# A change to a kernel

A Trainium2 kernel in raw Bass. Each change is traced through the code before it is run; then its result is given, and at the end why.

## The inputs

From the reference program:

~~~python
kernel_name = 'mk_conv_preact_d2_conv_nchw128_9fb589'
~~~

The reference program's inputs, by name, type and shape:

~~~text
x: float32 [16, 128, 48, 48]
L0_conv_p5_w: float32 [1, 128, 48, 48]
L0_conv_w6: float32 [128, 128]
L0_conv_w8: float32 [64, 1, 1, 5]
L0_conv_w10: float32 [128, 192]
L1_conv_dw_w: float32 [128, 1, 7, 7]
L1_conv_dw_b: float32 [128]
L1_conv_ln_g: float32 [128]
L1_conv_ln_b: float32 [128]
L1_conv_w1: float32 [512, 128]
L1_conv_b1: float32 [512]
L1_conv_w2: float32 [128, 512]
L1_conv_b2: float32 [128]
L1_conv_ls: float32 [128]
~~~

## The kernel

This version passes the check below. Parts that the changes do not touch are left out, as marked.

~~~python
from contextlib import ExitStack
import concourse.bass as bass
from concourse import mybir
F32 = mybir.dt.float32
BF16 = mybir.dt.bfloat16
ALU = mybir.AluOpType
ACT = mybir.ActivationFunctionType
AX_X = mybir.AxisListType.X
def build(nc, x, p5_w, w6t, w8, w10t, dw_rev, dw_b, ln_g, ln_b, w1t, b1, w2t, b2, ls, ident_in, gmat_in, edge_in, out):
    N, C, HW = x.shape
    W = H = 48
    P = 128
    GI = 8
    NG = N // GI
    XS = 3
    CH = 384
    NCH = HW // CH
    NT = HW // P
    HID = w1t.shape[1]
    NJ = HID // P
    HALF, HALO = W // 2, 3
    PW = HALF + 2 * HALO
    TR = 4
    TP = TR * PW
# ... lines 25 to 29 left out
    TAPS_H, TAPS_W = 3, 5
    NTAP = TAPS_H * TAPS_W
    EDGE = 3 * (TAPS_W // 2)
    NS = 3
    TROW = NS * NTAP
    TROWS = TROW + TROW + 2 * NTAP
    TAP_SETS = ((0, NS), (TROW, NS), (2 * TROW, 2))
    NR = NT + 1
    RL = 4 * TP
# ... lines 39 to 43 left out
    ST = SR // TR
    SP_ = SR * HALF
    GN_EPS, LN_EPS = 1e-5, 1e-5
    SCALE = -1.0 / (float(C) ** 0.5 * float(HW) ** 0.5)
    assert PW * KC + KC <= TP and SP_ == CH and 2 * SP_ * NK == HW
    t1pad = nc.dram_tensor("t1pad", (1 + NS * NR, P), BF16, kind="Internal")
    rvec = nc.dram_tensor("rvec", (C, RL), F32, kind="Internal")
    x1_dram = nc.dram_tensor("x1_dram", (N, C, HW), F32, kind="Internal").ap()
    with ExitStack() as ctx:
        def sb(name, shape, dtype=F32):
            return ctx.enter_context(nc.sbuf_tensor(name, shape, dtype))
        def sem(name):
            return ctx.enter_context(nc.semaphore(name))
        tiles = sb("tiles", [TP, C, TG])
        xin = sb("xin", [P, XS * HW])
        xn = sb("xn", [P, HW])
        t5 = sb("t5", [P, HW])
        p5 = sb("p5", [P, HW])
        xT = sb("xT", [P, HW])
        t5T = sb("t5T", [P, HW])
        xpad = sb("xpad", [P, 2, H, PW])
        shared = sb("shared", [P, UC * TB])
        ident = sb("ident", [P, P])
        gmat = sb("gmat", [P, P])
        w6s = sb("w6s", [P, P])
        wcT = sb("wcT", [TROWS, P], BF16)
        w1s = sb("w1s", [P, HID])
        w2s = sb("w2s", [P, NJ, P])
        dwb = sb("dwb", [TP, C])
        vecs = sb("vecs", [P, 12])
        m_sb = sb("m_sb", [P, P])
        g_sb = sb("g_sb", [P, P])
        gi_sb = sb("gi_sb", [P, P])
        t1 = sb("t1", [P, NT])
        t1s = sb("t1s", [P, NS, NR], BF16)
        t1rest = sb("t1rest", [P, NT])
        t1row = sb("t1row", [NS * NR, P], BF16)
        ident_b = sb("ident_b", [P, P], BF16)
# ... lines 82 to 88 stand in the diff
        lnmv = sb("lnmv", [TP, 2 * ST, 2])
        lnr = sb("lnr", [TP, 2, 2 * ST])
        minus_half = sb("minus_half", [P, 2 * ST])
        ps = ctx.enter_context(nc.psum_tensor("ps", [P, 8, 512], F32))
        taps = shared[0:TROWS, 0:HW // 2].bitcast(BF16)
        normed = shared[0:TP, 0:2 * ST * C].rearrange("p (t c) -> p t c", c=C)
        zT = shared[:, 2 * ST * C:2 * ST * C + 2 * SP_].rearrange("p (h q) -> p h q", h=2)
        hid = xT[:, 0:4 * SP_].rearrange("p (b q) -> p b q", b=2)
        mlp = xT[:, 4 * SP_:6 * SP_]
        x1c = t5T[:, :].rearrange("p (k q) -> p k q", k=NK)
        g_col, b_col, b2_col, ls_col, lsb2_col = (vecs[:, i:i + 1] for i in range(5))
        b1_cols = vecs[:, 5:5 + NJ]
        dws = t5[:, 0:K * K]
        spread = t5[:, 64:64 + RL]
        w8s = t5[0:C // 2, 1000:1000 + TAPS_W]
        w10s = xT[0:C // 2, 0:TAPS_H * P].rearrange("c (k o) -> c k o", k=TAPS_H)
        wc_sb = t5[:, 1100:1100 + NTAP]
        wc_part = t5[:, 1200:1200 + 24].bitcast(BF16).rearrange("o (s t) -> o s t", s=NS)
        wc_rest = t5[:, 1232:1232 + NTAP]
        wc_rows = t5[:, 1300:1300 + TROWS]
        zero_frame = t5[0:1 + NS * NR, 1500:1500 + P // 2].bitcast(BF16)
        consts_loaded = sem("consts_loaded")
        prep = sem("prep")
        prep_pe = sem("prep_pe")
        wc_split = sem("wc_split")
# ... lines 114 to 123 stand in the diff
        t1_ready, t1T_psum, t1row_ready = sem("t1_ready"), sem("t1T_psum"), sem("t1row_ready")
        t1_whole, t1_high, t1_left, t1_mid = sem("t1_whole"), sem("t1_high"), sem("t1_left"), sem("t1_mid")
        t1_stored, taps_loaded = sem("t1_stored"), sem("taps_loaded")
        taps_ready = sem("taps_ready")
        t5T_psum, t5T_ready = sem("t5T_psum"), sem("t5T_ready")
        t11_psum, t12_ready = sem("t11_psum"), sem("t12_ready")
        m_psum, m_ready = sem("m_psum"), sem("m_ready")
        g_psum, gs_ready, g_ready = sem("g_psum"), sem("gs_ready"), sem("g_ready")
        kept_ready = sem("kept_ready")
        cst_psum, cst_ready = sem("cst_psum"), sem("cst_ready")
        x1_psum, x1_ready = sem("x1_psum"), sem("x1_ready")
        x1_stored = sem("x1_stored")
        xpad_ready = sem("xpad_ready")
        tile_psum, tile_ready = sem("tile_psum"), sem("tile_ready")
        toep_loaded = [sem("toep_loaded0"), sem("toep_loaded1")]
        conv_psum = sem("conv_psum")
        even_free, odd_free = sem("even_free"), sem("odd_free")
        ln_part, ln_aggr, ln_var_eps, ln_rstd, ln_ready = sem("ln_part"), sem("ln_aggr"), sem("ln_var_eps"), sem("ln_rstd"), sem("ln_ready")
        normed_ready, z_psum, z_ready = sem("normed_ready"), sem("z_psum"), sem("z_ready")
        h_psum, h_ready = sem("h_psum"), sem("h_ready")
        y_psum, y_ready = sem("y_psum"), sem("y_ready")
        x1c_loaded = [sem(f"x1c_loaded{k}") for k in range(NK)]
        sum_ready = sem("sum_ready")
        out_stored = [sem(f"out_stored{k}") for k in range(NK)]
        E = mybir.EngineType
        passed = {e: sem(f"passed_{n}") for e, n in ((E.SP, "sync"), (E.PE, "tensor"), (E.Activation, "scalar"), (E.DVE, "vector"))}
        N_CONST = 16
        block = ctx.enter_context(nc.Block())
        def wait_apart(eng, *waits):
            for s, count in waits:
                eng.wait_ge(s, count)
            eng.sem_inc(passed[eng.engine], 1)
        def slot(n):
            return (n % XS) * HW
        @block.sync
        def _(sp):
            def const(dst, src):
                sp.dma_start(dst, src).then_inc(consts_loaded, 16)
            sp.dma_start(xin[:, 0:HW], x[0]).then_inc(x_loaded, 16)
# ... lines 163 to 166 left out
            const(gmat[:, :], gmat_in)
# ... lines 168 to 172 left out
            const(dwb[:, :], bass.AP(dw_b.tensor, 0, [[0, TP], [1, C]]))
# ... lines 174 to 178 left out
            for n in range(1, XS):
                sp.wait_ge(x_loaded, 16 * n)
                sp.dma_start(xin[:, n * HW:(n + 1) * HW], x[n]).then_inc(x_loaded, 16)
            def load_x(n):
                sp.wait_ge(x_loaded, 16 * n)
                sp.dma_start(xin[:, bass.ds(slot(n), HW)], x[bass.ds(n % N, 1)].rearrange("a p q -> p (a q)")).then_inc(x_loaded, 16)
            def t1_round_trip(n):
                sp.wait_ge(t1row_ready, n + 1)
                sp.dma_start(bass.AP(t1pad, P, [[P, NS * NR], [1, P]]), t1row[:, :]).then_inc(t1_stored, 16)
                sp.wait_ge(t1_stored, 16 * (n + 1))
                for first, parts in TAP_SETS:
                    for k in range(TAPS_H):
                        rows = parts * TAPS_W
                        sp.dma_start(taps[first + k * rows:first + (k + 1) * rows],
                                     bass.AP(t1pad, P + (2 * k - 2) * W - EDGE, [[NR * P, parts], [3, TAPS_W], [1, HW]])).then_inc(taps_loaded, 16)
            def store_x1(n):
                sp.wait_ge(x1_ready, NCH * n + NCH)
                sp.dma_start(x1_dram[bass.ds(n, 1)].rearrange("a p q -> p (a q)"), xin[:, bass.ds(slot(n), HW)]).then_inc(x1_stored, 16)
            def load_toeplitz(it, g, h):
                src = bass.AP(rvec, (it * UC + h * QC) * RL + 1, [[1, TP], [RL, QC], [1, TB]])
                sp.dma_start(shared[0:TP, h * QC * TB:(h + 1) * QC * TB].rearrange("p (c j) -> p c j", c=QC), src).then_inc(toep_loaded[h], 16)
            with sp.Fori(0, NG) as g:
                def free_slot(n):
                    sp.wait_ge(x1_stored, 16 * n + 16)
                    sp.wait_ge(xpad_ready, 2 * n + 2)
# ... lines 204 to 206 left out
                with sp.Fori(1, GI - 2) as i:
# ... lines 208 to 226 left out
                with sp.Fori(1, C // UC) as it:
# ... lines 228 to 231 left out
                def load_x1c(n, k):
                    sp.dma_start(x1c[:, k, :], x1_dram[bass.ds(n, 1), :, 2 * SP_ * k:2 * SP_ * (k + 1)].rearrange("a p q -> p (a q)")).then_inc(x1c_loaded[k], 16)
                def store_out(n, k):
                    sp.wait_ge(sum_ready, NK * n + k + 2)
                    sp.dma_start(out[bass.ds(n, 1), :, 2 * SP_ * k:2 * SP_ * (k + 1)].rearrange("a p q -> p (a q)"), x1c[:, k, :]).then_inc(out_stored[k], 16)
                for k in range(NK):
                    load_x1c(g * GI, k)
                with sp.Fori(0, GI - 1) as i:
                    for k in range(NK):
                        store_out(g * GI + i, k)
                        sp.wait_ge(out_stored[k], 16 * (g * GI + i) + 16)
                        load_x1c(g * GI + i + 1, k)
                for k in range(NK):
                    store_out(g * GI + GI - 1, k)
                wait_apart(sp, *((out_stored[k], 16 * GI * (g + 1)) for k in range(NK)))
        @block.tensor
        def _(pe):
            mm = nc.tensor.matmul
            pe.wait_ge(consts_loaded, 16 * N_CONST)
            for k in range(TAPS_H):
                last = mm(ps[:, 7, TAPS_W * k:TAPS_W * (k + 1)], w10s[:, k, :], w8s, start=True, stop=True)
            last.then_inc(prep_pe, 1)
# ... lines 254 to 264 stand in the diff
                        pe.wait_ge(xn_ready, 2 * n + (1 if k == 0 else 2))
                    if k >= 2:
                        pe.wait_ge(xT_ready, NCH * n + k - 1)
                    for j in range(3):
                        q = (3 * k + j) * P
                        last = nc.tensor.transpose(ps[:, k % 2, j * P:(j + 1) * P], xn[:, q:q + P], ident[:, :])
                    last.then_inc(xT_psum, 1)
            def t1T(n):
                pe.wait_ge(t1_ready, n + 1)
                mm(ps[0:NS * NR, 7, 0:P], t1s[:, :, :].rearrange("p s r -> p (s r)"), ident_b[:, :], start=True, stop=True).then_inc(t1T_psum, 1)
            def t5T_chunk(n, k, after_x1):
                if k == 0:
                    pe.wait_ge(t5_ready, n + 1)
                if k < 2 and after_x1:
                    pe.wait_ge(x1_ready, NCH * (n - 1) + NCH - 1 + k)
                if k >= 2:
                    pe.wait_ge(t5T_ready, NCH * n + k - 1)
                for j in range(3):
                    q = (3 * k + j) * P
                    last = nc.tensor.transpose(ps[:, 2 + k % 2, j * P:(j + 1) * P], t5[:, q:q + P], ident[:, :])
                last.then_inc(t5T_psum, 1)
            def t11_chunk(n, k):
# ... lines 287 to 290 left out
                for j in range(3):
                    q = (3 * k + j) * P
                    last = mm(ps[:, 4 + k % 2, j * P:(j + 1) * P], taps[:, q:q + P], wcT[:, :], start=True, stop=True)
                last.then_inc(t11_psum, 1)
            def m_chunk(n, k):
                pe.wait_ge(t5T_ready, NCH * n + k + 1)
                pe.wait_ge(t12_ready, NCH * n + k + 1)
                for j in range(3):
                    q = (3 * k + j) * P
                    last = mm(ps[:, 6, 0:P], t5T[:, q:q + P], xT[:, q:q + P], start=(k == 0 and j == 0), stop=(k == NCH - 1 and j == 2))
                if k == NCH - 1:
                    last.then_inc(m_psum, 1)
            def x1_chunk(n, k):
                if k == 0:
                    pe.wait_ge(g_ready, n + 1)
                if k >= 2:
                    pe.wait_ge(x1_ready, NCH * n + k - 1)
                mm(ps[:, 2 + k % 2, 0:CH], gi_sb[:, :], xin[:, bass.ds(slot(n) + k * CH, CH)], start=True, stop=True).then_inc(x1_psum, 1)
            def tile_chunk(n, k):
                if k in (0, NCH // 2):
                    pe.wait_ge(xpad_ready, 2 * n + (1 if k == 0 else 2))
                if k >= 2:
                    pe.wait_ge(tile_ready, NCH * n + k - 1)
                for j in range(4):
                    t = 4 * k + j
                    r = TR * (TH - 1 - t % TH)
# ... lines 317 to 379 stand in the diff
                            pe.wait_ge(toep_loaded[u // QC], 16 * (g * (C // UC) + it) + 16)
                        pe.wait_ge((even_free, odd_free)[u % 2], (g * (C // UC) + it) * (UC // 2) + u // 2 + 1)
                        T = shared[0:TP, u * TB:(u + 1) * TB]
                        o = ps[0:TP, u, 0:TG].rearrange("p (s t) -> p s t", t=TH)
                        r = tiles[:, bass.ds(it * UC + u, 1), :].rearrange("p a (s t) -> p (a s) t", t=TH)
                        mm(o, T[:, TP:2 * TP], r, start=True, stop=False)
                        mm(o[:, :, 0:TH - 1], T[:, 0:TP], r[:, :, 1:TH], start=False, stop=False)
                        mm(o[:, :, 1:TH], T[:, 2 * TP:3 * TP], r[:, :, 0:TH - 1], start=False, stop=True).then_inc(conv_psum, 1)
                wait_apart(pe, (even_free, (g + 1) * (C // 2) + UC // 2), (odd_free, (g + 1) * (C // 2) + UC // 2))
                def z_tiles(s):
                    pe.wait_ge(normed_ready, s + 1)
                    for h in range(2):
                        for t in range(ST):
                            last = nc.tensor.transpose(ps[:, h, t * TP:(t + 1) * TP], normed[:, h * ST + t, :], ident[0:TP, 0:TP])
                    last.then_inc(z_psum, 1)
                def up(s, j):
# ... lines 396 to 399 left out
                    for h in range(2):
                        last = mm(ps[:, 2 + 2 * (j % 2) + h, 0:SP_], w1s[:, j * P:(j + 1) * P], zT[:, h, :], start=True, stop=True)
                    last.then_inc(h_psum, 1)
                def down(s, j):
                    pe.wait_ge(h_ready, NJ * s + j + 1)
                    for h in range(2):
                        last = mm(ps[:, 6 + h, 0:SP_], w2s[:, j, :], hid[:, j % 2, h * SP_:(h + 1) * SP_], start=(j == 0), stop=(j == NJ - 1))
                    if j == NJ - 1:
                        last.then_inc(y_psum, 1)
                def step(s, more):
# ... lines 410 to 421 left out
                with pe.Fori(0, GI - 1) as i:
                    for k in range(NK):
                        step(NK * (n0 + i) + k, True)
                for k in range(NK):
                    step(NK * (n0 + GI - 1) + k, k < NK - 1)
                pe.wait_ge(y_ready, NK * (n0 + GI) + 1)
        @block.gpsimd
        def _(pool):
            pool.wait_ge(prep, 6)
            pool.dma_start(bass.AP(rvec, 0, [[RL, C], [1, RL]]), spread).then_inc(rvec_stored, 16)
            pool.dma_start(bass.AP(t1pad, 0, [[P, 1 + NS * NR], [1, P]]), zero_frame).then_inc(frame_stored, 16)
# ... lines 433 to 443 stand in the diff
                rows = taps.rearrange("t (r w) -> t r w", w=W)
                for side in range(2):
                    cols = rows[:, :, side * (W - EDGE):side * (W - EDGE) + EDGE]
                    last = nc.gpsimd.tensor_tensor(cols, cols, edge[:, side * EDGE:(side + 1) * EDGE].unsqueeze(1).to_broadcast([TROWS, H, EDGE]), ALU.mult)
                last.then_inc(taps_ready, 1)
            def ln_power(s):
                pool.wait_ge(ln_var_eps, s + 1)
                nc.gpsimd.tensor_tensor(lnr[:, 0, :], lnr[:, 0, :], minus_half[0:TP, :], ALU.pow).then_inc(ln_rstd, 1)
            def residual(n, s, k):
                pool.wait_ge(x1c_loaded[k], 16 * n + 16)
                pool.wait_ge(y_ready, s + 2)
# ... lines 455 to 470 stand in the diff
                        ln_power(NK * (n0 + i) + k + 1)
                        residual(n0 + i, NK * (n0 + i) + k, k)
                for k in range(NK):
                    if k < NK - 1:
                        ln_power(NK * (n0 + GI - 1) + k + 1)
                    residual(n0 + GI - 1, NK * (n0 + GI - 1) + k, k)
        @block.scalar
# ... lines 478 to 489 stand in the diff
                    copy(xT[:, k * CH:(k + 1) * CH], ps[:, k % 2, 0:CH]).then_inc(xT_ready, 1)
            def backwards(h, c):
# ... lines 492 to 504 stand in the diff
                    dst = tiles[:, :, bass.ds(i * TI + 4 * k, 4)].rearrange("p c t -> p t c")
                    copy(dst, ps[0:TP, 4 + k % 2, 0:4 * P].rearrange("p (t c) -> p t c", c=C)).then_inc(tile_ready, 1)
            def t5T_copies(n):
# ... lines 508 to 521 stand in the diff
                    if k == 0:
                        wait_apart(act, (x1_psum, NCH * n + 1), (cst_ready, n + 1))
                    else:
                        wait_apart(act, (x1_psum, NCH * n + k + 1))
                    nc.scalar.activation(xin[:, bass.ds(slot(n) + k * CH, CH)], ps[:, 2 + k % 2, 0:CH], ACT.Identity,
# ... lines 527 to 543 stand in the diff
                        wait_apart(act, (conv_psum, g * C + it * UC + u + 1))
                        nc.scalar.activation(tiles[:, bass.ds(it * UC + u, 1), :].rearrange("p a t -> p (a t)"), ps[0:TP, u, 0:TG],
                                             ACT.Identity, bias=dwb[:, bass.ds(it * UC + u, 1)]).then_inc(even_free, 1)
                def step(s):
                    for j in range(NJ):
                        act.wait_ge(h_psum, NJ * s + j + 1)
                        nc.scalar.activation(hid[:, j % 2, :].rearrange("p (h q) -> p h q", h=2), ps[:, 2 + 2 * (j % 2):4 + 2 * (j % 2), 0:SP_],
                                             ACT.Gelu_apprx_tanh, bias=b1_cols[:, j:j + 1]).then_inc(h_ready, 1)
                    act.wait_ge(y_psum, s + 1)
                    act.wait_ge(sum_ready, s + 1)
                    nc.scalar.activation(mlp.rearrange("p (h q) -> p h q", h=2), ps[:, 6:8, 0:SP_], ACT.Identity,
                                         scale=ls_col, bias=lsb2_col).then_inc(y_ready, 1)
                with act.Fori(0, GI) as i:
                    for k in range(NK):
                        step(NK * (n0 + i) + k)
                wait_apart(act, *((out_stored[k], 16 * (n0 + GI)) for k in range(NK)))
        @block.vector
        def _(dve):
            v = nc.vector
            v.memset(spread, 0.0).then_inc(prep, 1)
            v.memset(zero_frame, 0.0).then_inc(prep, 1)
            v.memset(xpad[:, :, :, :], 0.0).then_inc(prep, 1)
            v.memset(gn[:, :, :], 0.0).then_inc(prep, 1)
# ... lines 567 to 573 left out
            first = 2 * TP - KC * PW - KC
            v.tensor_copy(spread[:, first:first + K * PW].rearrange("p (y x) -> p y x", x=PW)[:, :, 0:K],
                          dws.rearrange("p (y x) -> p y x", x=K)).then_inc(prep, 1)
            dve.wait_ge(prep_pe, 1)
            v.tensor_copy(wc_sb, ps[:, 7, 0:NTAP]).then_inc(prep, 1)
# ... lines 579 to 585 left out
            v.tensor_tensor(wc_part[:, 2, 0:NTAP], wc_rest, wc_part[:, 1, 0:NTAP], ALU.subtract).then_inc(wc_split, 1)
            dve.wait_ge(wc_split, 4)
            for s, (first, parts) in enumerate(TAP_SETS):
                rows = wc_rows[:, first:first + parts * NTAP].rearrange("o (k r j) -> o r k j", k=TAPS_H, r=parts)
                for r in range(parts):
                    last = v.tensor_copy(rows[:, r], wc_part[:, s, 0:NTAP].rearrange("o (k j) -> o k j", j=TAPS_W))
            last.then_inc(prep, 1)
            v.tensor_copy(ident_b[:, :], ident[:, :]).then_inc(prep, 1)
            dve.wait_ge(prep_pe, 2)
            v.tensor_copy(wcT[:, 1:P], ps[0:TROWS, 6, 0:P - 1])
            v.tensor_copy(wcT[:, 0:1], ps[0:TROWS, 6, P - 1:P]).then_inc(prep, 1)
# ... lines 597 to 641 stand in the diff
                dve.wait_ge(t1_left, n + 1)
                v.tensor_copy(t1s[:, 1, 0:NT], t1rest[:, :]).then_inc(t1_mid, 1)
                dve.wait_ge(t1_mid, n + 1)
                v.tensor_tensor(t1s[:, 2, 0:NT], t1rest[:, :], t1s[:, 1, 0:NT], ALU.subtract).then_inc(t1_ready, 1)
# ... lines 646 to 702 stand in the diff
                        v.tensor_scalar(tiles[:, bass.ds(it * UC + u, 1), :].rearrange("p a t -> p (a t)"), ps[0:TP, u, 0:TG],
                                        dwb[:, bass.ds(it * UC + u, 1)], None, ALU.add).then_inc(odd_free, 1)
                wait_apart(dve, (even_free, (g + 1) * (C // 2) + UC // 2), (odd_free, (g + 1) * (C // 2) + UC // 2))
                def step(i, s, k):
                    idx = [(h * ST + t, i * TI + h * TH + ST * k + t) for h in range(2) for t in range(ST)]
                    def tile(m):
                        return tiles[:, :, bass.ds(m, 1)].rearrange("p c a -> p (c a)")
                    for j, m in idx:
                        last = v.bn_stats(lnst[:, j, :], tile(m))
                    last.then_inc(ln_part, 1)
                    wait_apart(dve, (ln_part, s + 1))
                    for j, m in idx:
                        last = v.bn_aggr(lnmv[:, j, :], lnst[:, j, :])
                    last.then_inc(ln_aggr, 1)
                    dve.wait_ge(ln_aggr, s + 1)
                    v.tensor_scalar(lnr[:, 0, :], lnmv[:, :, 1], LN_EPS, None, ALU.add).then_inc(ln_var_eps, 1)
                    dve.wait_ge(ln_rstd, s + 1)
                    v.scalar_tensor_tensor(out=lnr[:, 1, :], in0=lnmv[:, :, 0], scalar=-1.0, in1=lnr[:, 0, :],
                                           op0=ALU.mult, op1=ALU.mult).then_inc(ln_ready, 1)
                    dve.wait_ge(ln_ready, s + 1)
                    dve.wait_ge(z_psum, s + 1)
                    for j, m in idx:
                        last = v.tensor_scalar(normed[:, j, :], tile(m), lnr[:, 0, j:j + 1], lnr[:, 1, j:j + 1], ALU.mult, ALU.add)
                    last.then_inc(normed_ready, 1)
                    dve.wait_ge(z_psum, s + 2)
                    for h in range(2):
                        last = v.tensor_scalar(zT[:, h, :].rearrange("p (r w) -> p r w", w=HALF),
                                               ps[:, h, 0:ST * TP].rearrange("p (r w) -> p r w", w=PW)[:, :, HALO:HALO + HALF],
                                               g_col, b_col, ALU.mult, ALU.add)
                    last.then_inc(z_ready, 1)
                with dve.Fori(0, GI) as i:
                    for k in range(NK):
                        step(i, NK * (n0 + i) + k, k)
_INS = ["x", "p5_w", "w6t", "w8", "w10t", "dw_rev", "dw_b", "ln_g", "ln_b", "w1t", "b1", "w2t", "b2", "ls", "ident", "gmat", "edge"]
def kernel(**inputs):
# ... lines 738 to 741 left out
    N, C, H, W = a["x"].shape
    col = lambda v: v.reshape(-1, 1)
    arrays = {
        "x": a["x"].reshape(N, C, H * W),
        "p5_w": a["L0_conv_p5_w"].reshape(C, H * W),
# ... lines 747 to 759 left out
        "gmat": np.kron(np.eye(32, dtype=np.float32), np.full((C // 32, C // 32), 32 / C, np.float32)),
    }
    cols = np.r_[0:6, W - 6:W]
    inside = np.stack([(cols + 3 * j - 6 >= 0) & (cols + 3 * j - 6 < W) for j in range(5)])
# ... lines 764 to 770 left out
    out = nc.dram_tensor("out_0", (N, C, H * W), F32, kind="ExternalOutput").ap()
    build(nc, *args, out)
    r = run_bass_kernel_spmd(nc, [named], core_ids=[0])
    return r.results[0]["out_0"].reshape(N, C, H, W)
~~~

## The check

Each version is built for the chip and then run in the instruction-level simulator with its race detector on. The run must end, and the outputs must be finite and agree with the reference within bounds. A version can fail by a data race, a semaphore race, a deadlock, NaN or inf, wrong values, a read of memory that it has not written, or a refusal by the build. The simulator fills memory that was never written with NaN and refuses most reads of bytes that still belong to an earlier tile.

## Change 1, to the kernel above

~~~diff
--- before.py
+++ after.py
@@ -82,7 +82,7 @@
         edge = sb("edge", [TROWS, 2 * EDGE])
         st1 = sb("st1", [P, NCH, 6])
         st2 = sb("st2", [P, NCH, 6])
-        gn = sb("gn", [P, 7, 2])
+        gn = sb("gn", [P, 2, 7])
         kept = sb("kept", [P, 2])
         cst = sb("cst", [P, 1])
         lnst = sb("lnst", [TP, 2 * ST, 6])
@@ -114,10 +114,9 @@
         half_ready = sem("half_ready")
         frame_stored, rvec_stored = sem("frame_stored"), sem("rvec_stored")
         x_loaded = sem("x_loaded")
-        st1_part, st1_ready = sem("st1_part"), sem("st1_ready")
-        st2_part, st2_ready = sem("st2_part"), sem("st2_ready")
-        gn_mean, gn_neg, gn_dev, gn_square, gn_spread = (sem(f"gn_{s}") for s in ("mean", "neg", "dev", "square", "spread"))
-        gn_var, gn_var_eps, gn_rstd, gn_ready = sem("gn_var"), sem("gn_var_eps"), sem("gn_rstd"), sem("gn_ready")
+        GN_STEPS = ("part", "stats", "mean", "neg", "dev", "square", "spread", "var", "var_eps", "rstd", "ready")
+        gnx = {step: sem(f"gnx_{step}") for step in GN_STEPS}
+        gn1 = {step: sem(f"gn1_{step}") for step in GN_STEPS}
         xn_ready = sem("xn_ready")
         min_done, t5_ready = sem("min_done"), sem("t5_ready")
         xT_psum, xT_ready = sem("xT_psum"), sem("xT_ready")
@@ -254,11 +253,12 @@
             pe.wait_ge(prep, 8)
             nc.tensor.transpose(ps[0:TROWS, 6, 0:P], wc_rows, ident[:, :]).then_inc(prep_pe, 1)
             pe.wait_ge(prep, 10)
-            def group_mean(m):
-                mm(ps[:, 7, 0:2], gmat[:, :], gn[:, 0, :], start=True, stop=True).then_inc(gn_mean, 1)
-            def group_var(m):
-                pe.wait_ge(gn_spread, m + 1)
-                mm(ps[:, 7, 0:2], gmat[:, :], gn[:, 4, :], start=True, stop=True).then_inc(gn_var, 1)
+            def group_mean(n, c, at):
+                pe.wait_ge(at["stats"], n + 1)
+                mm(ps[:, 7, 0:1], gmat[:, :], gn[:, c, 0:1], start=True, stop=True).then_inc(at["mean"], 1)
+            def group_var(n, c, at):
+                pe.wait_ge(at["spread"], n + 1)
+                mm(ps[:, 7, 0:1], gmat[:, :], gn[:, c, 4:5], start=True, stop=True).then_inc(at["var"], 1)
             def xT_chunks(n, ks):
                 for k in ks:
                     if k in (0, NCH // 2):
@@ -317,63 +317,72 @@
                     src = xpad[:, t // TH, r:r + TR, :].rearrange("p r w -> p (r w)")
                     last = nc.tensor.transpose(ps[0:TP, 4 + k % 2, j * P:(j + 1) * P], src, ident[:, :])
                 last.then_inc(tile_psum, 1)
-            def layer0(n, m, prev, nxt):
+            def layer0(n, prev, nxt, nxt2):
+                if prev:
+                    group_mean(n - 1, 1, gn1)
                 for k in range(NCH):
                     t11_chunk(n, k)
                     if k:
                         m_chunk(n, k - 1)
-                    if k == 1:
-                        if nxt:
-                            pe.wait_ge(st1_ready, n + 2)
-                        if prev:
-                            pe.wait_ge(cst_ready, n)
-                            pe.wait_ge(st2_ready, n)
-                        group_mean(m)
-                    if k == 3:
-                        group_var(m)
+                    if prev and k == 1:
+                        group_var(n - 1, 1, gn1)
+                    if nxt and k >= 2:
+                        xT_chunks(n + 1, (k - 2,))
                 m_chunk(n, NCH - 1)
                 if nxt:
-                    xT_chunks(n + 1, range(0, 3))
+                    xT_chunks(n + 1, (NCH - 2, NCH - 1))
                 pe.wait_ge(m_ready, n + 1)
                 mm(ps[:, 6, 0:P], w6s[:, :], m_sb[:, :], start=True, stop=True).then_inc(g_psum, 1)
-                if nxt:
-                    xT_chunks(n + 1, range(3, 6))
                 if prev:
-                    for k in range(NCH):
+                    for k in range(4):
                         tile_chunk(n - 1, k)
-                pe.wait_ge(gn_var_eps, m + 1)
+                    pe.wait_ge(gn1["var_eps"], n)
                 if nxt:
                     t1T(n + 1)
+                if prev:
+                    for k in range(4, NCH):
+                        tile_chunk(n - 1, k)
+                if nxt:
                     pe.wait_ge(t1row_ready, n + 2)
                 pe.wait_ge(gs_ready, n + 1)
                 mm(ps[:, 7, 0:1], g_sb[:, :], kept[:, 1:2], start=True, stop=True).then_inc(cst_psum, 1)
                 for k in range(NCH):
                     x1_chunk(n, k)
+                    if nxt2 and k == 3:
+                        pe.wait_ge(cst_ready, n + 1)
+                        group_mean(n + 2, 0, gnx)
+                    if nxt2 and k == 5:
+                        group_var(n + 2, 0, gnx)
                 if nxt:
                     for k in range(NCH):
                         t5T_chunk(n + 1, k, True)
+                if nxt2:
+                    pe.wait_ge(gnx["var_eps"], n + 3)
+                else:
+                    pe.wait_ge(cst_ready, n + 1)
             with pe.Fori(0, NG) as g:
-                n0, m0 = g * GI, g * (GI + 2)
-                pe.wait_ge(st1_ready, n0 + 1)
-                group_mean(m0)
-                group_var(m0)
+                n0 = g * GI
+                group_mean(n0, 0, gnx)
+                group_var(n0, 0, gnx)
                 xT_chunks(n0, range(NCH))
-                pe.wait_ge(gn_var_eps, m0 + 1)
+                pe.wait_ge(gnx["var_eps"], n0 + 1)
                 t1T(n0)
+                pe.wait_ge(t1row_ready, n0 + 1)
+                group_mean(n0 + 1, 0, gnx)
+                group_var(n0 + 1, 0, gnx)
                 for k in range(NCH):
                     t5T_chunk(n0, k, False)
-                pe.wait_ge(t1row_ready, n0 + 1)
-                layer0(n0, m0 + 1, False, True)
-                with pe.Fori(1, GI - 1) as i:
-                    layer0(n0 + i, m0 + i + 1, True, True)
-                layer0(n0 + GI - 1, m0 + GI, True, False)
-                pe.wait_ge(st2_ready, n0 + GI)
-                pe.wait_ge(cst_ready, n0 + GI)
-                group_mean(m0 + GI + 1)
-                group_var(m0 + GI + 1)
+                pe.wait_ge(gnx["var_eps"], n0 + 2)
+                layer0(n0, False, True, True)
+                with pe.Fori(1, GI - 2) as i:
+                    layer0(n0 + i, True, True, True)
+                layer0(n0 + GI - 2, True, True, False)
+                layer0(n0 + GI - 1, True, False, False)
+                group_mean(n0 + GI - 1, 1, gn1)
+                group_var(n0 + GI - 1, 1, gn1)
                 for k in range(NCH):
                     tile_chunk(n0 + GI - 1, k)
-                wait_apart(pe, (gn_var_eps, m0 + GI + 2), (tile_ready, NCH * (n0 + GI)))
+                wait_apart(pe, (gn1["var_eps"], n0 + GI), (tile_ready, NCH * (n0 + GI)))
                 with pe.Fori(0, C // UC) as it:
                     for u in range(UC):
                         if u % QC == 0:
@@ -433,11 +442,11 @@
             nc.gpsimd.memset(minus_half[:, :], -0.5).then_inc(half_ready, 1)
             pool.wait_ge(half_ready, 1)
             pool.wait_ge(consts_loaded, 16 * N_CONST)
-            def gn_power(m):
-                pool.wait_ge(gn_var_eps, m + 1)
-                nc.gpsimd.tensor_tensor(gn[:, 5, :], gn[:, 5, :], minus_half[:, 0:2], ALU.pow).then_inc(gn_rstd, 1)
+            def gn_power(n, c, at):
+                pool.wait_ge(at["var_eps"], n + 1)
+                nc.gpsimd.tensor_tensor(gn[:, c, 5:6], gn[:, c, 5:6], minus_half[:, 0:1], ALU.pow).then_inc(at["rstd"], 1)
             def weigh(n):
-                pool.wait_ge(min_done, n + 1)
+                pool.wait_ge(min_done, 2 * n + 2)
                 nc.gpsimd.tensor_tensor(t5[:, :], t5[:, :], p5[:, :], ALU.mult).then_inc(t5_ready, 1)
             def zero_edges(n):
                 pool.wait_ge(taps_loaded, 16 * len(TAP_SETS) * TAPS_H * (n + 1))
@@ -455,16 +464,26 @@
                 xk = x1c[:, k, :].rearrange("p (r h w) -> p h r w", h=2, w=HALF)
                 nc.gpsimd.tensor_tensor(xk, xk, mlp.rearrange("p (h r w) -> p h r w", h=2, w=HALF), ALU.add).then_inc(sum_ready, 1)
             with pool.Fori(0, NG) as g:
-                n0, m0 = g * GI, g * (GI + 2)
-                gn_power(m0)
+                n0 = g * GI
+                gn_power(n0, 0, gnx)
                 weigh(n0)
+                gn_power(n0 + 1, 0, gnx)
                 zero_edges(n0)
-                with pool.Fori(0, GI - 1) as i:
-                    gn_power(m0 + i + 1)
-                    weigh(n0 + i + 1)
-                    zero_edges(n0 + i + 1)
-                gn_power(m0 + GI)
-                gn_power(m0 + GI + 1)
+                def layer0(n, prev, nxt, nxt2):
+                    if prev:
+                        gn_power(n - 1, 1, gn1)
+                    if nxt:
+                        weigh(n + 1)
+                    if nxt2:
+                        gn_power(n + 2, 0, gnx)
+                    if nxt:
+                        zero_edges(n + 1)
+                layer0(n0, False, True, True)
+                with pool.Fori(1, GI - 2) as i:
+                    layer0(n0 + i, True, True, True)
+                layer0(n0 + GI - 2, True, True, False)
+                gn_power(n0 + GI - 2, 1, gn1)
+                gn_power(n0 + GI - 1, 1, gn1)
                 ln_power(NK * n0)
                 with pool.Fori(0, GI - 1) as i:
                     for k in range(NK):
@@ -478,12 +497,12 @@
         def _(act):
             def copy(out_, in_):
                 return nc.scalar.activation(out_, in_, ACT.Identity)
-            def normalise(n, m):
-                wait_apart(act, (gn_ready, m + 1))
+            def normalise(n, again):
+                wait_apart(act, (gnx["ready"], n + 1), *([(min_done, 2 * n)] if again else []))
                 for h in range(2):
                     q = h * (HW // 2)
                     nc.scalar.activation(xn[:, q:q + HW // 2], xin[:, bass.ds(slot(n) + q, HW // 2)], ACT.Identity,
-                                         scale=gn[:, 5, 0:1], bias=gn[:, 6, 0:1]).then_inc(xn_ready, 1)
+                                         scale=gn[:, 0, 5:6], bias=gn[:, 0, 6:7]).then_inc(xn_ready, 1)
             def xT_copies(n, ks):
                 for k in ks:
                     act.wait_ge(xT_psum, NCH * n + k + 1)
@@ -492,13 +511,12 @@
                 full = xpad[:, h, :, :]
                 last = (H - 1) * PW + PW - 1 - c
                 return bass.AP(full.tensor, full.offset + last, [full.ap[0], [-PW, H], [-1, PW - HALO]])
-            def pad(n, m):
-                wait_apart(act, (gn_ready, m + 1))
+            def pad(n, h):
+                if h == 0:
+                    wait_apart(act, (gn1["ready"], n + 1))
                 v = xin[:, bass.ds(slot(n), HW)].rearrange("p (r w) -> p r w", w=W)
-                nc.scalar.activation(backwards(0, HALO), v[:, :, 0:PW - HALO], ACT.Identity,
-                                     scale=gn[:, 5, 1:2], bias=gn[:, 6, 1:2]).then_inc(xpad_ready, 1)
-                nc.scalar.activation(backwards(1, 0), v[:, :, HALF - HALO:W], ACT.Identity,
-                                     scale=gn[:, 5, 1:2], bias=gn[:, 6, 1:2]).then_inc(xpad_ready, 1)
+                to, cols = ((backwards(0, HALO), v[:, :, 0:PW - HALO]), (backwards(1, 0), v[:, :, HALF - HALO:W]))[h]
+                nc.scalar.activation(to, cols, ACT.Identity, scale=gn[:, 1, 5:6], bias=gn[:, 1, 6:7]).then_inc(xpad_ready, 1)
             def tile_copies(n, i):
                 for k in range(NCH):
                     wait_apart(act, (tile_psum, NCH * n + k + 1))
@@ -508,14 +526,12 @@
                 for k in range(NCH):
                     act.wait_ge(t5T_psum, NCH * n + k + 1)
                     copy(t5T[:, k * CH:(k + 1) * CH], ps[:, 2 + k % 2, 0:CH]).then_inc(t5T_ready, 1)
-            def layer0(n, i, m, prev, nxt):
-                if nxt:
-                    normalise(n + 1, m)
-                if prev:
-                    pad(n - 1, m)
-                if nxt:
-                    act.wait_ge(m_psum, n + 1)
-                    xT_copies(n + 1, range(NCH))
+            def layer0(n, i, prev, nxt, nxt2):
+                for k in range(NCH):
+                    if nxt:
+                        xT_copies(n + 1, (k,))
+                    if prev and k in (0, 2):
+                        pad(n - 1, k // 2)
                 if prev:
                     tile_copies(n - 1, i - 1)
                 for k in range(NCH):
@@ -527,17 +543,22 @@
                                          bias=cst[:, :]).then_inc(x1_ready, 1)
                 if nxt:
                     t5T_copies(n + 1)
+                if nxt2:
+                    normalise(n + 2, True)
             act.wait_ge(consts_loaded, 16 * N_CONST)
             with act.Fori(0, NG) as g:
-                n0, m0 = g * GI, g * (GI + 2)
-                normalise(n0, m0)
+                n0 = g * GI
+                normalise(n0, False)
                 xT_copies(n0, range(NCH))
+                normalise(n0 + 1, True)
                 t5T_copies(n0)
-                layer0(n0, 0, m0 + 1, False, True)
-                with act.Fori(1, GI - 1) as i:
-                    layer0(n0 + i, i, m0 + i + 1, True, True)
-                layer0(n0 + GI - 1, GI - 1, m0 + GI, True, False)
-                pad(n0 + GI - 1, m0 + GI + 1)
+                layer0(n0, 0, False, True, True)
+                with act.Fori(1, GI - 2) as i:
+                    layer0(n0 + i, i, True, True, True)
+                layer0(n0 + GI - 2, GI - 2, True, True, False)
+                layer0(n0 + GI - 1, GI - 1, True, False, False)
+                for h in range(2):
+                    pad(n0 + GI - 1, h)
                 tile_copies(n0 + GI - 1, GI - 1)
                 with act.Fori(0, C // UC) as it:
                     for u in range(0, UC, 2):
@@ -597,45 +618,50 @@
             v.tensor_tensor(lsb2_col, ls_col, b2_col, ALU.mult).then_inc(prep, 1)
             dve.wait_ge(frame_stored, 16)
             dve.wait_ge(rvec_stored, 16)
-            def moments(t, n, k):
-                (s, part) = ((st1, st1_part), (st2, st2_part))[t - 1]
-                v.bn_stats(s[:, k, :], xin[:, bass.ds(slot(n) + k * CH, CH)]).then_inc(part, 1)
-            def aggregate(t, n):
-                (s, part, ready) = ((st1, st1_part, st1_ready), (st2, st2_part, st2_ready))[t - 1]
-                wait_apart(dve, (part, NCH * (n + 1)))
-                v.bn_aggr(gn[:, 0:2, t - 1], s[:, :, :]).then_inc(ready, 1)
-            def gn_deviation(m):
-                dve.wait_ge(gn_mean, m + 1)
-                v.tensor_scalar(gn[:, 2, :], ps[:, 7, 0:2], -1.0, None, ALU.mult).then_inc(gn_neg, 1)
-                dve.wait_ge(gn_neg, m + 1)
-                v.tensor_tensor(gn[:, 3, :], gn[:, 0, :], gn[:, 2, :], ALU.add).then_inc(gn_dev, 1)
-                dve.wait_ge(gn_dev, m + 1)
-                v.tensor_tensor(gn[:, 3, :], gn[:, 3, :], gn[:, 3, :], ALU.mult).then_inc(gn_square, 1)
-                dve.wait_ge(gn_square, m + 1)
-                v.tensor_tensor(gn[:, 4, :], gn[:, 3, :], gn[:, 1, :], ALU.add).then_inc(gn_spread, 1)
-            def gn_variance(m):
-                dve.wait_ge(gn_var, m + 1)
-                v.tensor_scalar(gn[:, 5, :], ps[:, 7, 0:2], GN_EPS, None, ALU.add).then_inc(gn_var_eps, 1)
-            def gn_bias(m):
-                dve.wait_ge(gn_rstd, m + 1)
-                v.tensor_tensor(gn[:, 6, :], gn[:, 2, :], gn[:, 5, :], ALU.mult).then_inc(gn_ready, 1)
+            def moments(n, k, s, at):
+                v.bn_stats(s[:, k, :], xin[:, bass.ds(slot(n) + k * CH, CH)]).then_inc(at["part"], 1)
+            def aggregate(n, c, s, at):
+                wait_apart(dve, (at["part"], NCH * (n + 1)))
+                v.bn_aggr(gn[:, c, 0:2], s[:, :, :]).then_inc(at["stats"], 1)
+            def gn_deviation(n, c, at):
+                a = gn[:, c, :]
+                dve.wait_ge(at["mean"], n + 1)
+                v.tensor_scalar(a[:, 2:3], ps[:, 7, 0:1], -1.0, None, ALU.mult).then_inc(at["neg"], 1)
+                dve.wait_ge(at["neg"], n + 1)
+                v.tensor_tensor(a[:, 3:4], a[:, 0:1], a[:, 2:3], ALU.add).then_inc(at["dev"], 1)
+                dve.wait_ge(at["dev"], n + 1)
+                v.tensor_tensor(a[:, 3:4], a[:, 3:4], a[:, 3:4], ALU.mult).then_inc(at["square"], 1)
+                dve.wait_ge(at["square"], n + 1)
+                v.tensor_tensor(a[:, 4:5], a[:, 3:4], a[:, 1:2], ALU.add).then_inc(at["spread"], 1)
+            def gn_variance(n, c, at):
+                dve.wait_ge(at["var"], n + 1)
+                v.tensor_scalar(gn[:, c, 5:6], ps[:, 7, 0:1], GN_EPS, None, ALU.add).then_inc(at["var_eps"], 1)
+            def gn_bias(n, c, at):
+                dve.wait_ge(at["rstd"], n + 1)
+                v.tensor_tensor(gn[:, c, 6:7], gn[:, c, 2:3], gn[:, c, 5:6], ALU.mult).then_inc(at["ready"], 1)
             def stats_x(n):
                 wait_apart(dve, (x_loaded, 16 * n + 16))
                 for k in range(NCH):
-                    moments(1, n, k)
-                aggregate(1, n)
-            def shifted_min(n):
-                dve.wait_ge(xn_ready, 2 * n + 2)
-                a = xn[:, :].rearrange("p (r w) -> p r w", w=W)
-                o = t5[:, :].rearrange("p (r w) -> p r w", w=W)
+                    moments(n, k, st1, gnx)
+                aggregate(n, 0, st1, gnx)
+            def gn_x(n):
+                gn_deviation(n, 0, gnx)
+                gn_variance(n, 0, gnx)
+                gn_bias(n, 0, gnx)
+            def keep(n):
+                v.tensor_copy(kept[:, :], gn[:, 0, 5:7]).then_inc(kept_ready, 1)
+            def shifted_min(n, h, again):
+                dve.wait_ge(xn_ready, 2 * n + h + 1)
+                if again and h == 0:
+                    dve.wait_ge(t5T_psum, NCH * n)
+                a, o = (u[:, HW // 2 * h:HW // 2 * (h + 1)].rearrange("p (r w) -> p r w", w=W) for u in (xn, t5))
                 v.tensor_tensor(o[:, :, 1:W], a[:, :, 1:W], a[:, :, 0:W - 1], ALU.min)
                 v.tensor_tensor(o[:, :, 0:1], a[:, :, 0:1], a[:, :, W - 1:W], ALU.min).then_inc(min_done, 1)
-            def channel_max(n):
-                for h in range(2):
-                    dve.wait_ge(xT_ready, NCH * n + 3 * (h + 1))
-                    last = v.tensor_reduce(t1[:, 9 * h:9 * h + 9], xT[:, 9 * P * h:9 * P * (h + 1)].rearrange("p (a c) -> p a c", c=P), AX_X, ALU.max)
-                last.then_inc(t1_whole, 1)
-                dve.wait_ge(t1_whole, n + 1)
+            def channel_max(n, k):
+                dve.wait_ge(xT_ready, NCH * n + k + 1)
+                v.tensor_reduce(t1[:, 3 * k:3 * k + 3], xT[:, CH * k:CH * (k + 1)].rearrange("p (a c) -> p a c", c=P), AX_X, ALU.max).then_inc(t1_whole, 1)
+            def split_t1(n):
+                dve.wait_ge(t1_whole, NCH * (n + 1))
                 v.tensor_copy(t1s[:, 0, 0:NT], t1[:, :]).then_inc(t1_high, 1)
                 dve.wait_ge(t1_high, n + 1)
                 v.tensor_tensor(t1rest[:, :], t1[:, :], t1s[:, 0, 0:NT], ALU.subtract).then_inc(t1_left, 1)
@@ -646,57 +672,72 @@
             def t1_rows(n):
                 dve.wait_ge(t1T_psum, n + 1)
                 v.tensor_copy(t1row[:, :], ps[0:NS * NR, 7, 0:P]).then_inc(t1row_ready, 1)
-            def layer0(n, m, prev, nxt, nxt2):
-                dve.wait_ge(gn_ready, m)
-                v.tensor_copy(kept[:, :], gn[:, 5:7, 0]).then_inc(kept_ready, 1)
+            def layer0(n, prev, nxt, nxt2):
+                if prev:
+                    gn_deviation(n - 1, 1, gn1)
+                if nxt:
+                    shifted_min(n + 1, 0, True)
+                if prev:
+                    gn_variance(n - 1, 1, gn1)
+                if nxt:
+                    shifted_min(n + 1, 1, True)
+                if prev:
+                    gn_bias(n - 1, 1, gn1)
                 for k in range(NCH):
                     dve.wait_ge(t11_psum, NCH * n + k + 1)
                     q = k * CH
                     v.tensor_tensor(xT[:, q:q + CH], xT[:, q:q + CH], ps[:, 4 + k % 2, 0:CH], ALU.max).then_inc(t12_ready, 1)
-                    if k == 1:
-                        gn_deviation(m)
-                    if k == 2:
-                        gn_variance(m)
-                    if k == 3:
-                        gn_bias(m)
+                    if nxt and k >= 3:
+                        channel_max(n + 1, k - 3)
                 dve.wait_ge(m_psum, n + 1)
                 v.tensor_copy(m_sb[:, :], ps[:, 6, 0:P]).then_inc(m_ready, 1)
+                if nxt:
+                    channel_max(n + 1, 3)
                 dve.wait_ge(g_psum, n + 1)
                 v.tensor_scalar(g_sb[:, :], ps[:, 6, 0:P], SCALE, None, ALU.mult).then_inc(gs_ready, 1)
+                if nxt:
+                    channel_max(n + 1, 4)
+                    channel_max(n + 1, 5)
+                    split_t1(n + 1)
                 dve.wait_ge(gs_ready, n + 1)
                 dve.wait_ge(kept_ready, n + 1)
                 v.scalar_tensor_tensor(out=gi_sb[:, :], in0=g_sb[:, :], scalar=kept[:, 0:1], in1=ident[:, :],
                                        op0=ALU.mult, op1=ALU.add).then_inc(g_ready, 1)
                 if nxt:
-                    shifted_min(n + 1)
-                    channel_max(n + 1)
                     t1_rows(n + 1)
                 dve.wait_ge(cst_psum, n + 1)
                 v.tensor_copy(cst[:, :], ps[:, 7, 0:1]).then_inc(cst_ready, 1)
-                for k in range(NCH):
-                    wait_apart(dve, (x1_ready, NCH * n + k + 1))
-                    moments(2, n, k)
-                aggregate(2, n)
+                if nxt:
+                    keep(n + 1)
                 if nxt2:
                     stats_x(n + 2)
+                    gn_x(n + 2)
+                for k in range(NCH):
+                    wait_apart(dve, (x1_ready, NCH * n + k + 1))
+                    moments(n, k, st2, gn1)
+                aggregate(n, 1, st2, gn1)
             with dve.Fori(0, NG) as g:
-                n0, m0 = g * GI, g * (GI + 2)
+                n0 = g * GI
                 stats_x(n0)
-                gn_deviation(m0)
-                gn_variance(m0)
-                gn_bias(m0)
-                shifted_min(n0)
-                channel_max(n0)
+                gn_x(n0)
+                dve.wait_ge(gnx["ready"], n0 + 1)
+                keep(n0)
+                for h in range(2):
+                    shifted_min(n0, h, False)
+                for k in range(NCH):
+                    channel_max(n0, k)
+                split_t1(n0)
                 t1_rows(n0)
                 stats_x(n0 + 1)
-                layer0(n0, m0 + 1, False, True, True)
+                gn_x(n0 + 1)
+                layer0(n0, False, True, True)
                 with dve.Fori(1, GI - 2) as i:
-                    layer0(n0 + i, m0 + i + 1, True, True, True)
-                layer0(n0 + GI - 2, m0 + GI - 1, True, True, False)
-                layer0(n0 + GI - 1, m0 + GI, True, False, False)
-                gn_deviation(m0 + GI + 1)
-                gn_variance(m0 + GI + 1)
-                gn_bias(m0 + GI + 1)
+                    layer0(n0 + i, True, True, True)
+                layer0(n0 + GI - 2, True, True, False)
+                layer0(n0 + GI - 1, True, False, False)
+                gn_deviation(n0 + GI - 1, 1, gn1)
+                gn_variance(n0 + GI - 1, 1, gn1)
+                gn_bias(n0 + GI - 1, 1, gn1)
                 with dve.Fori(0, C // UC) as it:
                     for u in range(1, UC, 2):
                         dve.wait_ge(conv_psum, g * C + it * UC + u + 1)
~~~

### Trace

1. The diff, hunk by hunk.
- `gn` becomes [P, 2, 7]: context 0 for the input statistics, context 1 for the x1 statistics. Still 14 floats.
- The shared GN semaphores become the dicts `gnx` and `gn1`, 11 each.
- PE: `group_mean`/`group_var` work on one column of bank 7 with per-image counts. `layer0` spreads `xT_chunks`, the group matmuls, `t1T` and `tile_chunk`.
- Pool: `gn_power(n, c, at)`; `weigh` waits for `2 * n + 2`; new `layer0`.
- ACT: `normalise` one image further ahead, `pad` by halves, interleaved `xT_copies`.
- DVE: per-half `shifted_min`, per-chunk `channel_max`, `split_t1`, `keep`, and a new order in `layer0`.

2. Group prologue, n0 = 0. DVE runs `stats_x(0)` (part 6, stats 1), then `gn_x(0)`. PE sends mean 1, then waits for spread 1 and sends var 1. DVE raises var_eps to 1, Pool raises rstd to 1, DVE raises ready to 1. ACT normalises, xn_ready becomes 2. DVE does both `shifted_min` halves, min_done 2, and `weigh(0)` waits for exactly 2. The prologue moves with no missing setter.

3. Second prologue image. PE waits `t1row_ready` 1 before `group_mean(1, 0, gnx)`, so the bank 7 bytes from `t1T(0)` have been read. DVE reaches `stats_x(1)` and `gn_x(1)` after `t1_rows(0)`. ACT's `normalise(1, True)` wants gnx ready 2 and min_done 2, both met without t5T. PE's t5T chunks wait on `t5_ready` 1 and then on ACT's copies. PE ends with var_eps 2. No cycle.

4. Is `keep(n + 1)` safe with no direct wait on gnx ready n + 2? DVE earlier waited for `xn_ready` 2(n+1)+2 in `shifted_min(n + 1, 1, True)`, and ACT made those increments only after `(gnx["ready"], n + 2)`. That chain orders columns 5 and 6 before the copy. The earlier readers of `kept` are the cst matmul, closed by `dve.wait_ge(cst_psum, n + 1)`, and the `gi_sb` instruction, which stands on DVE before `t1_rows(n + 1)`, whose t1row_ready PE awaits before the cst matmul, so the same wait closes it too. Nothing wrong surfaces here.

5. layer0(0, False, True, True). DVE: shifted_min(1, 0) wants xn_ready 3 and t5T_psum 6, both supplied by the prologue; half 1 gives min_done 4. Then the max loop. At k = 3 `channel_max(1, 0)` wants xT_ready 7. PE issues `xT_chunks(1, (0,))` at k = 2, after `m_chunk(0, 1)`, which wants t12_ready 2, already given by DVE trips 0 and 1. The same holds at k = 4 (PE trip 3, t12 3) and k = 5 (PE trip 4, t12 4). Overwriting xT chunk 0 is safe in order: `m_chunk(0, 0)` ran on PE before the transpose whose xT_psum ACT awaits.

6. Rest of layer0(0). t1_ready 2 comes from `split_t1(1)` before g_ready; PE `t1T(1)` follows, DVE `t1_rows(1)` gives t1row_ready 2, then the cst matmul. After x1 chunk 3 PE wants cst_ready 1 and gnx stats 3, set by DVE's `stats_x(2)`. PE's `group_var(2, 0, gnx)` wants spread 3, from `gn_deviation(2)`. x1 activations are on ACT and need only cst_ready. Pool: weigh(1) at min_done 4, gn_power(2), zero_edges(1). DVE finishes with gn1 stats 1. On the printed waits this trip ends.

7. Bank 7 reuse at the boundary: PE leaves layer0(0) after gnx var_eps 3, so DVE has read image 2's variance before `group_mean(0, 1, gn1)` writes column 0. That closes the bank overwrite.

8. layer0(1, True, True, True), the first trip of `Fori(1, GI - 2)`. Counts at entry: t12_ready 6, gn1 mean 0, var 0, stats 1.
PE order: `group_mean(0, 1, gn1)` → mean 1; `t11_chunk(1, 0)`; at k = 1 `t11_chunk(1, 1)`, then `m_chunk(n, k - 1)`, then `if prev and k == 1: group_var(n - 1, 1, gn1)`.
`m_chunk(1, 0)` begins with `pe.wait_ge(t5T_ready, NCH * n + k + 1)` = 7 and `pe.wait_ge(t12_ready, NCH * n + k + 1)` = 7.

9. Who raises t12_ready to 7? Only `v.tensor_tensor(xT..., ALU.max).then_inc(t12_ready, 1)` in the DVE max loop. In DVE's `layer0(1)` that loop comes after `gn_deviation(0, 1, gn1)`, `shifted_min(2, 0, True)`, `gn_variance(0, 1, gn1)`, `shifted_min(2, 1, True)` and `gn_bias`.

10. Does `gn_variance` need PE? It starts with `dve.wait_ge(at["var"], n + 1)`, so gn1 var 1. The only increment of that semaphore is in PE's `group_var(0, 1, gn1)`, queued behind `m_chunk(1, 0)`.
- PE: stopped on t12_ready >= 7, value 6, with var 1 behind it.
- DVE: stopped on gn1 var >= 1, value 0, with t12 7 behind it.

11. Could one side slip past? A semaphore wait holds its own in-order queue, so DVE cannot start the max. The PE reordering covers LDWEIGHTS only; the Trainium skill's TensorE page says MATMULs start and complete in program order. Another supplier of either count? The DVE layer code is printed whole in the diff and no other line names t12_ready; `at["var"]` appears with `then_inc` only in `group_var`. The old code had `gn_variance(m)` inside the max loop at k == 2 and `group_var` at k == 3, so the max chunks fed PE first; that arrangement has been removed.

12. The rest, briefly. ACT in layer0(1) takes `xT_copies(2, (0,))` first, which needs PE trip k = 2 and therefore also stops. Pool waits for gn1 var_eps 1. Both are victims. The [P, 1] operands of the GN chain all have per-step waits (neg, dev, square, spread, var_eps, rstd), and Pool touches only SBUF. No illegal operand appears.

13. Weighing. No printed line gives a race, wrong value or unwritten read before image 1, and the PE/DVE cycle does not depend on timing: it closes on every schedule at the first layer with `prev` true. The forecast is a hang between `m_chunk(1, 0)` and `gn_variance(0, 1, gn1)`.

Verdict before the run: it deadlocks (chance of passing: 2 in 100).

### Result

The version deadlocked.

~~~text
DeadlockException: Deadlock detected!
simulate(): machine quiescent with 30 timeline(s) still parked — deadlock:
  core 0 I-2023: parked on SemWait { wait: SyncWait { sync_type: semaphore, id: 127, ant_name: Some("gn1_var_eps"), wait_mode: sem_ge_reg, wait_value: None, wait_reg: Some("Pool_tmp_2020") }, receive_overhead_ns: 35 }
  core 0 I-2346: parked on SemWait { wait: SyncWait { sync_type: semaphore, id: 133, ant_name: Some("xT_psum"), wait_mode: sem_ge_reg, wait_value: None, wait_reg: Some("Activation_tmp_2343") }, receive_overhead_ns: 8 }
  core 0 I-3437: parked on SemWait { wait: SyncWait { sync_type: semaphore, id: 126, ant_name: Some("gn1_var"), wait_mode: sem_ge_reg, wait_value: None, wait_reg: Some("DVE_tmp_3414") }, receive_overhead_ns: 7 }
  core 0 I-4294: parked on SemWait { wait: SyncWait { sync_type: semaphore, id: 160, ant_name: Some("xpad_ready"), wait_mode: sem_ge_reg, wait_value: None, wait_reg: Some("SP_tmp_146") }, receive_overhead_ns: 0 }
  core 0 I-813: parked on SemWait { wait: SyncWait { sync_type: semaphore, id: 148, ant_name: Some("t12_ready"), wait_mode: sem_ge_reg, wait_value: None, wait_reg: Some("PE_tmp_809") }, receive_overhead_ns: 29 }
[cut]
~~~

## Why change 1 failed

Another version passed the same check. Against the failing version:

~~~diff
--- before.py
+++ after.py
@@ -319,13 +319,15 @@
                 last.then_inc(tile_psum, 1)
             def layer0(n, prev, nxt, nxt2):
                 if prev:
+                    pe.wait_ge(cst_ready, n)
+                    pe.wait_ge(gnx["var_eps"], n + 1 + (1 if nxt else 0))
                     group_mean(n - 1, 1, gn1)
                 for k in range(NCH):
                     t11_chunk(n, k)
+                    if prev and k == 1:
+                        group_var(n - 1, 1, gn1)
                     if k:
                         m_chunk(n, k - 1)
-                    if prev and k == 1:
-                        group_var(n - 1, 1, gn1)
                     if nxt and k >= 2:
                         xT_chunks(n + 1, (k - 2,))
                 m_chunk(n, NCH - 1)
@@ -338,6 +340,7 @@
                         tile_chunk(n - 1, k)
                     pe.wait_ge(gn1["var_eps"], n)
                 if nxt:
+                    pe.wait_ge(gnx["var_eps"], n + 2)
                     t1T(n + 1)
                 if prev:
                     for k in range(4, NCH):
@@ -356,10 +359,6 @@
                 if nxt:
                     for k in range(NCH):
                         t5T_chunk(n + 1, k, True)
-                if nxt2:
-                    pe.wait_ge(gnx["var_eps"], n + 3)
-                else:
-                    pe.wait_ge(cst_ready, n + 1)
             with pe.Fori(0, NG) as g:
                 n0 = g * GI
                 group_mean(n0, 0, gnx)
@@ -372,7 +371,6 @@
                 group_var(n0 + 1, 0, gnx)
                 for k in range(NCH):
                     t5T_chunk(n0, k, False)
-                pe.wait_ge(gnx["var_eps"], n0 + 2)
                 layer0(n0, False, True, True)
                 with pe.Fori(1, GI - 2) as i:
                     layer0(n0 + i, True, True, True)
~~~

The rule comes from the code: each engine meets its semaphore waits in program order, so a signal queued behind a wait cannot satisfy that wait's own supplier. In `layer0` with `prev` true, first for n = 1, PE runs `m_chunk(n, k - 1)` at k = 1 before `group_var(n - 1, 1, gn1)`. `m_chunk(1, 0)` needs t12_ready 7, but image 0 left it at 6. The seventh increment is in DVE's max loop, which stands after `gn_variance(n - 1, 1, gn1)`. That call waits for `at["var"]` to reach 1, and only the queued `group_var` increments it.

The message names both sides: I-813 is parked on t12_ready and I-3437 on gn1_var. Pool (gn1_var_eps), ACT (xT_psum) and SP (xpad_ready) are likely victims. Register wait values are not printed, so n = 1 rests on the code.

In the earlier kernel, `gn_variance(m)` ran after the k = 2 max and `group_var(m)` at k == 3, so the `NCH * n + 3` that `m_chunk(n, 2)` needs of t12_ready, ahead of `group_var(m)`, did not stand behind DVE's wait for the variance.

The repair puts `group_var` ahead of `m_chunk` at k == 1, which removes the cycle. The wait moves in the same and later hunks do not touch it. A chip would hang too (not run): the Trainium skill's page on debugging hangs lists an unsatisfiable set of semaphore waits as a cause, and its TensorE page keeps MATMULs in program order.

The trace in hindsight. The forecast was right, and by the real cause. Steps 8 to 10 decided it: t12_ready 7 wanted against 6 held, gn1 var 1 wanted against 0. Both recount correctly, and the parked t12_ready and gn1_var waits agree.

Step 6 is false in "need only cst_ready": the first x1 activation waits for `(x1_psum, NCH * n + 1)` as well as `cst_ready`, and later ones wait for x1_psum. This changes nothing in the finding.

The result supports step 12: ACT is parked on xT_psum and Pool on gn1_var_eps. The trace named no second fault.

To carry over. When a change moves a cross-engine handshake out of or across a chunk loop, write both engines' queues side by side for the first trip with that branch active, and check that each awaited increment stands ahead of any wait that depends on it.
